# A change to a kernel

A Trainium2 kernel in raw Bass. Each change is traced through the code before it is run; then its result is given, and at the end why.

## The inputs

From the reference program:

~~~python
kernel_name = 'mk_seq_postln_d1_jaxref_r8_c4c50a'
~~~

The reference program's inputs, by name, type and shape:

~~~text
L0_attn_x: float32 [2, 1024, 256]
L0_attn_w_aq: float32 [4, 4, 256, 128]
L0_attn_w_ak: float32 [4, 256, 128]
L0_attn_w_av: float32 [4, 256, 128]
L0_attn_w_ao: float32 [4, 4, 128, 256]
L0_ffn_gate_w: float32 [256, 64]
L0_ffn_bias: float32 [64]
L0_ffn_w_gate: float32 [64, 256, 96]
L0_ffn_w_up: float32 [64, 256, 96]
L0_ffn_w_down: float32 [64, 96, 256]
L0_ffn_ws_gate: float32 [256, 96]
L0_ffn_ws_up: float32 [256, 96]
L0_ffn_ws_down: float32 [96, 256]
~~~

## The kernel

This version passes the check below. Parts that the changes do not touch are left out, as marked.

~~~python
from contextlib import ExitStack
import numpy as np
import concourse.bass as bass
from concourse import mybir
ALU = mybir.AluOpType
ACT = mybir.ActivationFunctionType
AX_X = mybir.AxisListType.X
F32 = mybir.dt.float32
F32R = mybir.dt.float32r
BF16 = mybir.dt.bfloat16
U32 = mybir.dt.uint32
P = 128
B, T, M = 2, 1024, 256
G, H, D = 4, 4, 128
NT = T // P
TILES = B * NT
MC = M // P
HD = H * D
NEG = -1e30
EPS = 1e-5
E, K, F = 64, 6, 96
EG, KG = 8, 4
SCALE = 2.5
CAP = 2 * (256 * K // E)
PAIRS = E // 2
HOMES = 28
BEFORE_ROUTING = 7
SLOT_CUTS = (0, 2, 8, 14, 20, 26, PAIRS)
SLOT_CHUNKS = len(SLOT_CUTS) - 1
CHUNK_AT = {n: g for g, n in enumerate(SLOT_CUTS[:-1])}
EB = 6
TURNS = 3
TABLES = 2 * TURNS
HALF = P // 2
TOKENS = B * T
TABLE = TOKENS + P
FINAL = 8
PER_ROW = TOKENS // P // FINAL
W_AT, T_AT, ROW = M, M + E, M + E + 4
FAR = 1.0e5
ABOVE, GONE = 1e30, -3e38
SLOTS = E * HALF
USED = HALF + CAP
BLANKS = 4
UNITS = TILES * G
HEADS = UNITS * H
PTB = 3
LAG = 2
RING = 3
XB = 4
QB = 3
VF = 2
VS = NT - VF
PRE_BANKS = 8
BLOCKS = ["K", 0, 1, 2, 3, "V"]
CHUNK = 4
CHUNKS = TILES // CHUNK
CW = CHUNK * P
HT = T // CW
SETS = 3
HIGH_AT = {("xt", 2): ["V"], ("projv", 1): ["K"], ("projv", 2): [0], ("proj", 0, "K", 1, 0): [1],
           ("proj", 0, 0, 0, 0): [2], ("proj", 0, 0, 1, 0): [3]}
LOW_AT = {("xt", 2): ["V"], ("projv", 1): ["K"], ("projv", 2): [0], ("proj", 0, "K", 1, 0): [1],
          ("proj", 0, 0, 1, 0): [2], ("proj", 0, 1, 1, 0): [3]}
MISC_AT = ("projv", CHUNK)
BLOCKS_IN_TURN = ["V", "K", 0, 1, 2, 3]
def blocks(u):
    return u // G % NT + 1
BETWEEN = [
    (("htlo",), -2, (None, 0, 0, None)),
    (("pick", 1), -2, (None, 0, 0, None)),
    (("sd",), -2, (None, 1, 1, None)),
    (("pick", 2), -2, (None, 1, 1, None)),
    (("pick", 3), -2, (None, 1, 1, None)),
    (("zadd",), -2, (None, 2, 2, None)),
    (("pick", 4), -2, (None, 2, 2, None)),
    (("pick", 5), -2, (None, 2, 2, None)),
    (("pick", 6), -2, (1, 3, 3, 0)),
    (("pick", 7), -2, (1, 3, 3, 1)),
    (("count",), -2, (2, 4, 4, 2)),
    (("fit",), -2, (3, 5, 5, 2)),
    (("place",), -2, (4, 5, 5, 4)),
    (("scat", 0), -2, (5, 6, 6, 5)),
    (("outproj",), -1, (6, 7, 6, 6)),
    (("yadd",), -1, (7, 8, 7, 7)),
    (("scat", 1), -2, (9, 9, 9, 6)),
    (("norm",), -1, (9, 9, 8, 8)),
    (("x1t",), -1, (10, 10, 9, 9)),
    (("x1lo",), -1, (11, 11, 10, 9)),
    (("scat", 2), -2, (13, 13, 13, 7)),
    (("rtr",), -1, (12, 12, 11, 10)),
    (("sig",), -1, (13, 13, 12, 10)),
    (("shared",), -1, (14, 14, 12, 10)),
    (("pick", 0), -1, (15, 15, 13, 11)),
    (("ht",), -1, (15, 15, 13, 12)),
    (("htlo",), -1, (None, None, 14, 12)),
    (("pick", 1), -1, (None, None, 14, 13)),
    (("sd",), -1, (None, None, 15, 13)),
    (("zadd",), -1, (None, None, 15, 13)),
    (("pick", 2), -1, (None, None, 14, 13)),
    (("pick", 3), -1, (None, None, 14, 14)),
    (("pick", 4), -1, (None, None, 15, 14)),
    (("pick", 5), -1, (None, None, 15, 15)),
]
def projections():
    seq = [("xt", i) for i in range(CHUNK)] + [("projv", i) for i in range(CHUNK)]
    for c in range(CHUNKS):
        for name in BLOCKS[:-1]:
            if c % HT and name == "K":
                seq += [("tab", c, t) for t in range(2)] if c < HT else []
            for a in range(2):
                if c == 0 and name == "K" and a == 0:
                    seq += [("tab", 0, t) for t in range(2)]
                seq += [("proj", c, name, a, z) for z in range(2)] + [("rope", c, name, a)]
                if a == 0 and name != "K" and c + 1 < CHUNKS:
                    seq.append(("xt", (c + 1) * CHUNK + name))
                if (c, name, a) == (CHUNKS - 1, 1, 1):
                    seq += [("qsplit", 0), ("qsplit", 1)]
                if c == 2 and a == 1 and name != "K":
                    seq.append(("ksplit", 0, name))
            if name != "K" and c >= 1:
                seq.append(("projv", c * CHUNK + name))
    return seq
KSPLIT_AT = [14, 16, 18, 20]
K_LOAD_AT = [(8, 2), (9, 2), (10, 2), (11, 2)]
BLANK_AT = [(c, name, 0, 1) for c in range(CHUNKS) for name in (0, 2)]
def schedule():
    seq, waiting = [], []
    def product():
        u, j = waiting.pop(0)
        seq.append(("pv", u, j))
        if j == blocks(u) - 1:
            seq.append(("omul", u))
            if 0 <= u - NT * G + 1 < G:
                seq.append(("vsplit", u - NT * G + 1))
    def lagging(n):
        u, h = divmod(n, H)
        for j in range(-(-h * blocks(u) // H), -(-(h + 1) * blocks(u) // H)):
            seq.append(("ptrans", u, j))
            waiting.append((u, j))
            if len(waiting) > LAG:
                product()
            yield j
    def drain(below):
        while waiting and waiting[0][0] < below:
            product()
    def misc(i, at):
        out = []
        for step, ahead, heads in BETWEEN:
            tile = i + ahead
            if heads[min(i % NT, len(heads) - 1)] != at or not 0 <= tile < TILES:
                continue
            out.append((step[0], tile) + step[1:])
        return out
    late = H + 1
    for n in range(HEADS):
        u, h = divmod(n, H)
        i, g = divmod(u, G)
        seq.append(("score", u, h))
        if h == 0 and 1 <= u < UNITS - 1:
            seq.append(("qsplit", u + 1))
        before = n - late
        first = True
        if before >= 0:
            for _ in lagging(before):
                if first:
                    seq.append(("exp", u, h))
                first = False
        if first:
            seq.append(("exp", u, h))
        if (g, h) == (1, 2):
            drain(i * G)
        if h == 1 and u in KSPLIT_AT:
            seq.append(("ksplit", 1, KSPLIT_AT.index(u)))
        seq += misc(i, n % (G * H))
    p = TILES - 1
    seq += [("pick", p - 1, 6), ("pick", p - 1, 7), ("count", p - 1), ("fit", p - 1), ("place", p - 1)]
    seq += [("scat", p - 1, n) for n in range(3)]
    for m in range(HEADS - late, HEADS):
        for _ in lagging(m):
            pass
    drain(UNITS)
    seq += [(s, p) for s in ("outproj", "yadd", "norm", "x1t", "x1lo", "rtr", "sig")] + [("pick", p, n) for n in range(8)]
    seq += [("count", p), ("fit", p), ("place", p)] + [("scat", p, n) for n in range(3)]
    seq += [(s, p) for s in ("shared", "ht", "htlo", "sd", "zadd")]
    return seq
PRE_RINGED = ("xt", "tab", "proj", "projv")
RINGED = ("ptrans", "outproj", "x1t", "rtr", "ht", "count", "sd")
def ring_places(seq):
    places, turns, m, n = {}, [0] * (PRE_BANKS + RING), 0, 0
    for s in seq:
        if s[0] in PRE_RINGED:
            r = 4 + m % 4 if s in LAST else m % PRE_BANKS
            m += 1
        elif s[0] in RINGED:
            r = PRE_BANKS + n % RING
            n += 1
        else:
            continue
        places[s] = (r, turns[r])
        turns[r] += 1
    return places
def both_stages():
    first, then = projections(), schedule()
    at = first.index(LAST[0])
    assert first[at:] == LAST
    seq = first[:at]
    for h, between in enumerate(((), LAST[:3], LAST[3:], ())):
        seq += then[2 * h:2 * h + 2] + list(between)
    return seq + then[2 * H:]
LAST = [("proj", CHUNKS - 1, 3, 1, 0), ("proj", CHUNKS - 1, 3, 1, 1), ("rope", CHUNKS - 1, 3, 1), ("projv", TILES - 1)]
SEQ = both_stages()
PLACE = ring_places(SEQ)
PRE_TURNS = [sum(r == n for r, _ in PLACE.values()) for n in range(PRE_BANKS)]
PT_AT = {s[1:]: n for n, s in enumerate(s for s in SEQ if s[0] == "ptrans")}
PT_ALL = len(PT_AT)
PS_AT = {k: n for n, k in enumerate(k for k in PT_AT if k[1] >= VF)}
PROJ_AT = {s: n for n, s in enumerate(s for s in SEQ if s[0] in ("proj", "projv"))}
PROJ_ALL = len(PROJ_AT)
ROPE_AT = {s[1:]: n for n, s in enumerate(s for s in SEQ if s[0] == "rope")}
NAMES = len(BLOCKS) - 1
def chunk_of(step):
    return step[1] // CHUNK if step[0] == "projv" else step[1]
def ropes_until(c, name):
    return ROPE_AT[(c, name, 1)] + 1
def build(nc, x, w_aq, w_ak, w_av, w_ao, gate_w, bias, w_gate, w_up, w_down, ws_gate, ws_up, ws_down,
          rope_cos, rope_sin, out):
    slot_rows = nc.dram_tensor("slot_rows", (E * HALF, ROW), F32, kind="Internal").ap()
    inverses = nc.dram_tensor("inverses", (2, P * H), F32, kind="Internal").ap()
    qk_rows = nc.dram_tensor("qk_rows", (NAMES * HD, TOKENS), F32, kind="Internal").ap()
    v_rows = nc.dram_tensor("v_rows", (VS * P, G * D), F32, kind="Internal").ap()
    sums = nc.dram_tensor("sums", (TABLES * TABLE, M), F32, kind="Internal").ap()
    xf = x.rearrange("b t m -> (b t) m")
    of = out.rearrange("b t m -> (b t) m")
    with ExitStack() as ctx:
        def sb(name, shape, dt, where=ctx):
            return where.enter_context(nc.sbuf_tensor(name, shape, dt))
        def sem(name):
            return ctx.enter_context(nc.semaphore(name))
# ... lines 240 to 259 left out
        att = ExitStack()
# ... lines 261 to 268 left out
        pre = ExitStack()
        w_two = sb("w_two", [P, 6, 2, HD * MC], F32R, pre)
        prods = [sb(f"prods{n}", [P, 2, 2, CW], F32, pre) for n in range(2)] + prods
        v_out = sb("v_out", [P, HD], F32, pre)
        tab_raw = sb("tab_raw", [P, 2, NT, D // 2], F32, pre)
        tab = sb("tab", [P, 2, T], F32, pre)
        xt_hi = sb("xt_hi", [P, 2, MC, CW], F32R, pre)
        xt_lo = sb("xt_lo", [P, 2, MC, CW], F32R, pre)
        pre.close()
        q_raw = sb("q_raw", [P, QB, HD], F32, att)
        qt_hi = sb("qt_hi", [P, 2, HD], F32R, att)
        qt_lo = sb("qt_lo", [P, 2, HD], F32R, att)
        probs = sb("probs", [P, 2, H, T], F32, att)
        whole = ExitStack()
        pt = sb("pt", [P, PTB, HD], F32, whole)
        whole.close()
        pt_hi = sb("pt_hi", [P, PTB, HD], F32R, att)
        pt_lo = sb("pt_lo", [P, PTB, HD], F32R, att)
        ot = sb("ot", [P, G, HD], F32, att)
        x1t_hi = sb("x1t_hi", [P, MC, P], F32R, att)
        x1t_lo = sb("x1t_lo", [P, MC, P], F32R, att)
        wo = sb("wo", [P, G * H, M], F32, att)
        inv_row = sb("inv_row", [P, 2, HD], F32, att)
        y_sb = sb("y_sb", [P, M], F32, att)
        z_sb = sb("z_sb", [P, M], F32, att)
        ht_hi = sb("ht_hi", [F, P], F32R, att)
        ht_lo = sb("ht_lo", [F, P], F32R, att)
        sig = sb("sig", [P, E + F], F32, att)
        hid = sb("hid", [P, F], F32, att)
        biased = sb("biased", [P, E], F32, att)
# ... lines 299 to 302 left out
        fits = sb("fits", [P, E], F32, att)
        ahead = sb("ahead", [P, E], F32, att)
        inv_t = sb("inv_t", [P, 2, 32], F32, att)
        stats = sb("stats", [P, 6], F32, att)
# ... lines 307 to 310 left out
        v_sb.append(sb("v1", [P, G, VF, D], F32, att))
        x_sb = sb("x_sb", [P, XB, M], F32, att)
# ... lines 313 to 326 left out
        exp = ExitStack()
# ... lines 328 to 347 left out
        s_ps = ctx.enter_context(nc.psum_tensor("s_ps", [P, 2, T], F32))
        o_ps = ctx.enter_context(nc.psum_tensor("o_ps", [P, 512], F32))
        ring = ctx.enter_context(nc.psum_tensor("ring", [P, RING, 512], F32))
# ... lines 351 to 369 left out
        x_loaded = [sem(f"x_loaded{n}") for n in range(XB)]
# ... lines 371 to 397 left out
        o_ready = sem("o_ready")
        attn_ready = sem("attn_ready")
        var_ready = sem("var_ready")
# ... lines 401 to 436 left out
        def score_cols(n):
            few = blocks(n // H) <= 4
            start = 512 * (n // 2 % 2) if few else 0
            return slice(start, start + blocks(n // H) * P)
        def scores_used(n):
            few = blocks(n // H) <= 4 and (n < 2 or blocks((n - 2) // H) <= 4)
            return n - 3 if few else n - 1
        GATE_UP = 2 * 2 * MC * F
        def gate_up_weights(n, e, c):
            return wexp[:, n % HOMES, 0:GATE_UP].rearrange("p (e a c f) -> p e a c f", e=2, a=2, c=MC)[:, e, :, c, :]
        def down_weights(n, e):
            return wexp[0:F, n % HOMES, GATE_UP + e * M:GATE_UP + (e + 1) * M]
        def bytes_of(*tiles):
            return sum(int(np.prod(z.shape[1:])) * 4 for z in tiles)
        def weights(tile, name):
            if name == "V":
                return tile.rearrange("p (h c d) -> p c h d", h=H, c=MC)
            return tile.rearrange("p (c z x) -> p c z x", c=MC, z=2)
        def by_halves(tile, name, raw):
            if name == "V":
                return tile
            if raw:
                return tile.rearrange("p (h y d) -> p y h d", h=H, d=D // 2)
            return tile.rearrange("p (y h d) -> p y h d", h=H, d=D // 2)
# ... lines 461 to 465 left out
        def load_k(eng, b, g):
            for z in range(2):
                eng.dma_start(kt_lo[b][z * D // 2:(z + 1) * D // 2, g, :].bitcast(F32),
                              rows_of[0, z, g * D // 2:(g + 1) * D // 2, b * T:(b + 1) * T]).then_inc(k_loaded, 16)
        def rope_done(eng, c, name):
            for n in range(2 * SETS):
                eng.wait_ge(rope_stored[n], 16 * len(range(n // 2, ropes_until(c, name), SETS)))
        PASSES = ((0, 0), (0, 1), (1, 0))
        PROJ_PASSES = [(xp, wp, c) for xp, wp in ((0, 0), (1, 0), (0, 1)) for c in range(MC)]
        def read(eng, step):
            r, turn = PLACE[step]
            eng.wait_ge(ring_read[r], turn + 1)
        def reader(ins, step):
            ins.then_inc(ring_read[PLACE[step][0]], 1)
        def bank(step):
            r = PLACE[step][0]
            if r < 4:
                return s_ps[:, r // 2, r % 2 * 512:r % 2 * 512 + 512]
            return o_ps[:, :] if r == 4 else ring[:, (r - 5) % RING, :]
        def wide(ap, n):
            return ap.rearrange("p (a x) -> p a x", a=1).to_broadcast([P, n, ap.shape[1]])
        def used(eng, semaphore, n):
            if n > 0:
                eng.wait_ge(semaphore, n)
        def x_bank(n):
            return s_ps[:, 0, n % 2 * 512:n % 2 * 512 + MC * P]
        def gate_bank(n):
            return s_ps[:, 1, n % 2 * 512:n % 2 * 512 + 2 * F]
        def hidden_bank(n):
            return (o_ps[0:F, 0:P], ring[0:F, 2, 0:P])[n % 2]
        def down_bank(n):
            return ring[:, n % 2, 0:M]
        def sum_rows(c):
            if c % 2 == 1:
                return fsum[:, c, 0, :]
            return (ring[:, 0, :], ring[:, 1, :], ring[:, 2, :], o_ps[:, :])[c // 2]
# ... lines 502 to 506 left out
        def _(sp):
            def load_x(n):
                i = n % TILES
                sp.dma_start(x_sb[:, n % XB, :], xf[i * P:(i + 1) * P, :]).then_inc(x_loaded[n % XB], 16)
            load_x(0)
            load_x(1)
# ... lines 513 to 533 left out
            def load_v(g):
                sp.dma_start(v[:, g, 1, :, :].bitcast(F32),
                             v_rows[:, g * D:(g + 1) * D].rearrange("(n p) d -> p n d", p=P)
                             ).then_inc(v_loaded[g % 2], 16)
            def load_pair(n):
                k = n % HOMES
                for a, w in enumerate((w_gate, w_up)):
                    dst = wexp[:, k, 0:GATE_UP].rearrange("p (e a y) -> p e a y", e=2, a=2)[:, :, a, :]
                    sp.dma_start(dst, w[2 * n:2 * n + 2, :, :].rearrange("e (p c) f -> p e (c f)", c=MC)
                                 ).then_inc(experts_loaded[k], 16)
                sp.dma_start(wexp[0:F, k, GATE_UP:].rearrange("f (e m) -> f e m", e=2),
                             w_down[2 * n:2 * n + 2, :, :].rearrange("e f m -> f e m")
                             ).then_inc(experts_loaded[k], 16)
            homes = [0]
            def load_homes(*left, most=HOMES):
                there = min(bytes_of(*left) // bytes_of_home, HOMES, homes[0] + most)
                for n in range(homes[0], there):
                    load_pair(n)
                homes[0] = max(homes[0], there)
            def blank_sums(i):
                sp.dma_start(table_rows[i * P:(i + 1) * P, 1:, :],
                             blank[:, 0:M].rearrange("p (a r) -> p a r", a=1).to_broadcast([P, TABLES - 1, M])
                             ).then_inc(experts_blank, 16)
# ... lines 557 to 560 left out
            for s in SEQ:
# ... lines 562 to 583 left out
                if s == ("score", 1, 0):
                    sp.wait_ge(xt_ready, TILES)
                    load_x(TILES - 1 + XB)
                    sp.wait_ge(proj_ready, PROJ_ALL)
                if s[0] == "x1t":
                    sp.wait_ge(var_ready, s[1] + 1)
                    if s[1] + XB < TILES:
                        load_x(TILES + s[1] + XB)
                    for i in range(s[1] + 1 if s[1] else 0, min(s[1] + 2, TILES)):
                        blank_sums(i)
                if s[0] == "ptrans" and s[2] == 0:
# ... lines 595 to 600 left out
                    sp.wait_ge(inv_stored, 64 * (u + 1))
                    used(sp, o_ready, u - 1)
                    sp.dma_start(inv_row[:, u % 2, :],
                                 inverses[u % 2:u % 2 + 1, :].to_broadcast([P, P * H])
                                 ).then_inc(inv_loaded[u % 2], 16)
                if s[0] == "omul" and 11 * G <= s[1] < UNITS - G:
                    sp.wait_ge(scores_ready, HEADS // B)
                    sp.wait_ge(pv_done, PT_ALL // B)
                    load_homes(kt[0], v_sb[0], most=1)
                for g in range(G):
                    if s == ("ptrans", UNITS - G + g, 0 if g else NT - 1):
                        sp.wait_ge(scores_ready, HEADS - H * (G - 1 - g))
                        load_homes(kt[0], v_sb[0], *[kt[1][:, 0, :, :]] * (g + 1))
                if s == ("omul", UNITS - 2):
                    sp.wait_ge(pv_done, PT_AT[(UNITS - 2, blocks(UNITS - 2) - 1)] + 1)
                    load_homes(kt[0], v_sb[0], kt[1], *[v[:, 0, :, :, :]] * (G - 1))
                if s == ("outproj", TILES - 1):
                    sp.wait_ge(pv_done, PT_ALL)
                    load_homes(kt[0], v_sb[0], kt[1], v, q_raw, qt_hi, qt_lo, probs, pt_hi, pt_lo, most=BEFORE_ROUTING)
                if s[0] == "zadd":
                    i = s[1]
                    read(sp, ("sd", i))
                    sp.dma_start(sums[i * P:(i + 1) * P, :], z_sb[:, :]).then_inc(z_stored, 16)
            sp.wait_ge(attn_ready, TILES)
            sp.wait_ge(srow_loaded[1], 16)
            load_homes(kt[0], v_sb[0], kt[1], v, q_raw, qt_hi, qt_lo, probs, pt_hi, pt_lo, ot)
            sp.wait_ge(z_stored, 16 * TILES)
            for n in range(HOMES, PAIRS):
                sp.wait_ge(dn_ready, SLOT_CUTS[2] + 4 * (n - HOMES))
                load_pair(n)
            for n in range(TURNS):
                sp.wait_ge(erow_sent[n], 16 * len(range(n, PAIRS, TURNS)))
            for c in range(FINAL):
# ... lines 634 to 640 left out
        def _(pool):
            own = [0]
            def link(ins):
                own[0] += 1
                ins.then_inc(pool_own, 1)
                pool.wait_ge(pool_own, own[0])
# ... lines 647 to 675 left out
            for s in SEQ:
# ... lines 677 to 689 left out
                    u = s[1]
                    pool.wait_ge(q_hi_ready, u + 1)
                    pool.tensor_tensor(qt_lo[:, u % 2, :], q_raw[:, u % QB, :], qt_hi[:, u % 2, :].bitcast(F32),
                                       ALU.subtract).then_inc(q_ready, 1)
                if s[0] == "vsplit":
                    g = s[1]
                    pool.wait_ge(v_later_hi, g + 1)
                    pool.tensor_tensor(v[:, g, 1, :, :], v[:, g, 1, :, :].bitcast(F32), v[:, g, 0, :, :].bitcast(F32),
                                       ALU.subtract).then_inc(v_later, 1)
                if s[0] == "yadd":
                    pool.wait_ge(var_ready, s[1] + 1)
                    pool.tensor_tensor(rstd[:, :], var_eps[:, :], minus_half[:, :], ALU.pow).then_inc(rstd_ready, 1)
                if s[0] == "exp" and 1 <= s[1] <= G and s[2] == 1:
                    g = s[1] - 1
                    pool.wait_ge(proj_ready, PROJ_ALL)
                    pool.dma_start(wo[:, g * H:(g + 1) * H, :], w_ao[g].rearrange("h d m -> d h m")
                                   ).then_inc(wo_loaded, 16)
                if s[0] == "scat":
                    i, part = s[1:]
                    if i == part == 0:
                        pool.wait_ge(blank_stored, 16 * (SLOTS // P // BLANKS))
                    if part == 0:
                        pool.wait_ge(placed, i + 1)
                    for k in range(2 * part, 2 * part + 2):
# ... lines 714 to 716 left out
                        ).then_inc(scattered[i % 2], 16)
            pool.wait_ge(experts_blank, 16 * (TILES + 1))
            pool.wait_ge(z_stored, 16 * TILES)
            for n in range(PAIRS):
                if n in CHUNK_AT:
# ... lines 722 to 733 left out
        def _(act):
            def split(hi, raw):
                return act.activation(hi, raw, ACT.Copy)
            def load_q(u):
                i, g = divmod(u, G)
                rope_done(act, i // CHUNK, g)
                for z in range(2):
                    src = rows_of[1 + g, z, :, i * P:(i + 1) * P].rearrange("(h d) t -> d h t", h=H)
                    act.dma_start(q_raw[z * D // 2:(z + 1) * D // 2, u % QB, :].rearrange("d (h t) -> d h t", h=H), src
                                  ).then_inc(q_loaded[u % QB], 16)
            for s in SEQ:
# ... lines 745 to 809 left out
                if kind == "exp":
# ... lines 811 to 813 left out
                    if u < 2:
                        act.wait_ge(proj_ready, PROJ_ALL if u else PROJ_AT[("proj", CHUNKS - 1, 2, 1, 1)] + 1)
                    else:
                        act.wait_ge(ptrans_ready, PT_AT[(u - 2, blocks(u - 2) - 1)] + 1)
                        act.wait_ge(inv_ready, u - 1)
                    act.activation(probs[:, u % 2, h, 0:blocks(u) * P], s_ps[:, n % 2, score_cols(n)], ACT.Exp,
# ... lines 820 to 838 left out
                if kind == "rtr":
                    act.wait_ge(rtr_ready, s[1] + 1)
                    if s[1] >= 1:
                        act.wait_ge(picked, s[1])
                    act.activation(sig[:, :], bank(s)[:, 0:E + F], ACT.Exp, scale=-1.0).then_inc(exp_ready, 1)
                if kind == "ht":
                    act.wait_ge(ht_ready, s[1] + 1)
# ... lines 846 to 850 left out
            for n in range(2):
                act.wait_ge(scattered[n], 8 * K * TILES)
            def load_slots(g):
                a, b = SLOT_CUTS[g:g + 2]
                act.dma_start(srow[:, a:b, :], slot_rows[a * P:b * P, :].rearrange("(n p) r -> p n r", p=P)
                              ).then_inc(srow_loaded[g], 16)
            for g in range(3):
                load_slots(g)
            act.wait_ge(z_stored, 16 * TILES)
            def slots_in(n):
                act.wait_ge(st_ready, n + 1)
                used(act, gu_ready, n - 1)
                act.activation(sxt[:, n % 2, :, :], x_bank(n).rearrange("p (c s) -> p c s", c=MC),
                               ACT.Copy).then_inc(sxt_ready, 1)
            def gate_sig(n):
                act.wait_ge(gu_ready, n + 1)
                used(act, hid_e_ready, n - 1)
                act.activation(gsig[:, n % 2, :], gate_bank(n)[:, 0:F], ACT.Sigmoid).then_inc(gsig_ready, 1)
            def rows_out(n):
                act.wait_ge(dn_ready, n + 1)
                if n in CHUNK_AT:
                    act.wait_ge(slots_known, CHUNK_AT[n] + 1)
                used(act, erow_sent[(n - EB) % TURNS], 16 * ((n - EB) // TURNS + 1))
                act.activation(erow[:, n % EB, :], down_bank(n), ACT.Copy, scale=slot_w[:, n:n + 1]
                               ).then_inc(erow_ready, 1)
# ... lines 876 to 893 left out
        def _(pe):
            def begin(step):
                r, turn = PLACE[step]
                if turn >= 1:
                    pe.wait_ge(ring_read[r], turn)
                elif r >= PRE_BANKS:
                    pe.wait_ge(ring_read[r - RING], PRE_TURNS[r - RING])
            pe.wait_ge(ident_ready, 1)
            for s in SEQ:
# ... lines 903 to 907 left out
                if kind == "xt":
                    i = s[1]
                    pe.wait_ge(x_loaded[i % XB], 16 * (i // XB + 1))
                    xc = x_sb[:, i % XB, :].rearrange("t (p c) -> t c p", c=MC)
                    for c in range(MC):
# ... lines 913 to 921 left out
                if kind in ("proj", "projv"):
# ... lines 923 to 925 left out
                    read(pe, ("xt", s[1] if name == "V" else c * CHUNK + CHUNK - 1))
                    pe.wait_ge(whi_ready, BLOCKS_IN_TURN.index(name) + 1)
                    for turn, (xp, wp, m) in enumerate(PROJ_PASSES):
                        if wp == 1 and m == 0:
                            pe.wait_ge(wlo_ready, BLOCKS_IN_TURN.index(name) + 1)
                        xs, ws = (xt_hi, xt_lo)[xp][:, c % 2, m, :], weights(w_two[:, n, wp, :], name)[:, m, :, :]
                        if name == "V":
# ... lines 933 to 970 left out
                if kind == "pv":
# ... lines 972 to 974 left out
                    if g == 0 and j == blocks(u) - 1 and (i < NT or j < VF):
                        read(pe, ("projv", i))
                    if j == VF and i == NT + VF:
                        pe.wait_ge(v_later, g + 1)
                    if j == 0 and u >= 1:
                        pe.wait_ge(o_ready, u)
                    if n == 0:
                        pe.wait_ge(ring_read[4], PRE_TURNS[4])
                    first, last = j == 0, j == blocks(u) - 1
                    if j < VF:
                        ins = pe.matmul(o_ps[:, :], v_sb[i // NT][:, g, j, :], pt[:, n % PTB, :], start=first, stop=last)
                    else:
                        for vp, pp in PASSES:
                            ins = pe.matmul(o_ps[:, :], v[:, g, vp, j - VF, :], (pt_hi, pt_lo)[pp][:, n % PTB, :],
                                            start=False, stop=(last and vp == 1))
                    ins.then_inc(pv_done, 1)
                if kind == "outproj":
                    i = s[1]
                    pe.wait_ge(wo_loaded, 16 * G)
                    for h in range(G * H):
                        if h % H == 0:
                            pe.wait_ge(o_ready, G * i + h // H + 1)
                        ins = pe.matmul(bank(s)[:, 0:M], ot[:, h // H, (h % H) * P:(h % H + 1) * P], wo[:, h, :],
                                        start=(h == 0), stop=(h == G * H - 1))
                    ins.then_inc(attn_ready, 1)
                if kind == "x1t":
                    i = s[1]
                    pe.wait_ge(x1_ready, i + 1)
                    xc = row[:, i % 2, 0:M].rearrange("t (p c) -> t c p", c=MC)
                    for c in range(MC):
                        ins = pe.transpose(bank(s)[:, c * P:(c + 1) * P], xc[:, c, :], ident[:, :])
                    ins.then_inc(x1t_ready, 1)
                if kind == "rtr":
                    read(pe, ("x1t", s[1]))
                    pe.wait_ge(wmisc_lo_ready, 2)
                    for c in range(MC):
# ... lines 1011 to 1030 left out
            def slots_t(n):
                if n in CHUNK_AT:
                    pe.wait_ge(srow_loaded[CHUNK_AT[n]], 16)
                used(pe, sxt_ready, n - 1)
                xc = srow[:, n, 0:M].rearrange("t (p c) -> t c p", c=MC)
                for c in range(MC):
                    ins = pe.transpose(x_bank(n)[:, c * P:(c + 1) * P], xc[:, c, :], ident[:, :])
                ins.then_inc(st_ready, 1)
            def gate_up(n):
                pe.wait_ge(experts_loaded[n % HOMES], 48 * (n // HOMES + 1))
                pe.wait_ge(sxt_ready, n + 1)
                used(pe, hid_e_ready, n - 1)
                for e in range(2):
                    half = slice(e * HALF, (e + 1) * HALF)
                    for c in range(MC):
                        ins = pe.matmul(gate_bank(n)[half, :], sxt[:, n % 2, c, half], gate_up_weights(n, e, c),
                                        start=(c == 0), stop=(c == MC - 1))
                ins.then_inc(gu_ready, 1)
            def hidden_t(n):
                pe.wait_ge(hid_e_ready, n + 1)
                used(pe, hid_t_ready, n - 1)
                pe.transpose(hidden_bank(n), hid_e[:, n % 2, :], ident[:, :]).then_inc(htr_ready, 1)
            def down(n):
                pe.wait_ge(hid_t_ready, n + 1)
                used(pe, erow_ready, n - 1)
                for e in range(2):
                    half = slice(e * HALF, (e + 1) * HALF)
                    ins = pe.matmul(down_bank(n)[half, :], hid_t[:, n % 2, half], down_weights(n, e),
                                    start=True, stop=True)
                ins.then_inc(dn_ready, 1)
# ... lines 1061 to 1079 left out
        def _(dve):
            def low(lo, raw, hi):
                return dve.tensor_tensor(lo, raw, hi.bitcast(F32), ALU.subtract)
            links = [0]
            def later(ins):
                links[0] += 1
                ins.then_inc(dve_own, 1)
            def settled():
                dve.wait_ge(dve_own, links[0])
            def after(ins):
                later(ins)
                settled()
            def each(ap, n):
                return ap.rearrange("p (x a) -> p x a", a=1).to_broadcast([P, ap.shape[1], n])
            for s in SEQ:
                if s == ("score", 0, 0):
                    dve.wait_ge(const_ready, 2)
                for name in LOW_AT.get(s, []):
                    n = BLOCKS.index(name)
                    dve.wait_ge(whi_ready, BLOCKS_IN_TURN.index(name) + 1)
                    low(by_halves(w_two[:, n, 1, :], name, False), by_halves(w_raw[:, n, :], name, True),
                        by_halves(w_two[:, n, 0, :], name, False)).then_inc(wlo_ready, 1)
# ... lines 1102 to 1140 left out
                if kind == "ptrans" and s[2] == 0:
                    u = s[1]
                    dve.wait_ge(probs_ready, H * (u + 1))
                    used(dve, inv_stored, 64 * (u - 1))
                    after(dve.reciprocal(inv_sum[:, u % 2, 0:H], row_sum[:, u % 2, :]))
                    dve.transpose(inv_t[:, u % 2, :], inv_sum[:, u % 2, :]).then_inc(inv_ready, 1)
                if kind == "ptrans" and s[2] >= VF:
                    n = PT_AT[s[1:]]
                    dve.wait_ge(p_hi_ready, PS_AT[s[1:]] + 1)
                    reader(low(pt_lo[:, n % PTB, :], bank(s), pt_hi[:, n % PTB, :]), s)
                if kind == "omul":
                    u = s[1]
                    i, g = divmod(u, G)
                    dve.wait_ge(inv_loaded[u % 2], 16 * (u // 2 + 1))
                    dve.wait_ge(pv_done, PT_AT[(u, blocks(u) - 1)] + 1)
                    if i >= 1:
                        dve.wait_ge(attn_ready, i)
                    if u == 0:
                        dve.wait_ge(v_stored, 16 * VS)
                    dve.tensor_tensor(ot[:, g, :], o_ps[:, :], inv_row[:, u % 2, :], ALU.mult).then_inc(o_ready, 1)
                if kind == "yadd":
                    i, s = s[1], ("outproj", s[1])
                    dve.wait_ge(attn_ready, i + 1)
                    if i == 0:
                        dve.wait_ge(wo_loaded, 16 * G)
                    n = TILES + i
                    dve.wait_ge(x_loaded[n % XB], 16 * (n // XB + 1))
                    reader(dve.tensor_tensor(y_sb[:, :], bank(s)[:, 0:M], x_sb[:, n % XB, :], ALU.add), s)
                    read(dve, s)
                    after(dve.bn_stats(stats[:, :], y_sb[:, :]))
                    after(dve.bn_aggr(mean_var[:, :], stats[:, :]))
                    dve.tensor_scalar(var_eps[:, :], mean_var[:, 1:2], EPS, None, ALU.add).then_inc(var_ready, 1)
                if kind == "norm":
                    i = s[1]
                    dve.wait_ge(rstd_ready, i + 1)
                    if i >= 2:
                        dve.wait_ge(scattered[i % 2], 16 * K * (i // 2))
                    dve.tensor_scalar(row[:, i % 2, 0:M], y_sb[:, :], mean_var[:, 0:1], rstd[:, 0:1],
                                      ALU.subtract, ALU.mult).then_inc(x1_ready, 1)
                    after(dve.tensor_scalar(token[:, :], token[:, :], float(P), None, ALU.add))
                    dve.tensor_copy(row[:, i % 2, T_AT:T_AT + 1], token[:, :])
                if kind == "x1lo":
                    s = ("x1t", s[1])
                    dve.wait_ge(x1t_hi_ready, s[1] + 1)
                    reader(low(x1t_lo[:, :, :], bank(s)[:, 0:MC * P].rearrange("p (c t) -> p c t", c=MC),
                               x1t_hi[:, :, :]), s)
                if kind == "sig":
# ... lines 1188 to 1250 left out
                if kind == "place":
# ... lines 1252 to 1257 left out
                    dve.tensor_scalar(slot_u[:, i % 2, :], slot8[:, :], -1.0, float(SLOTS), ALU.mult, ALU.add
                                      ).then_inc(placed, 1)
            dve.wait_ge(placed, TILES)
            dve.tensor_copy(dve_cell[:, :], slot8[:, 0:1]).then_inc(attention_left, 1)
            links[0] = 0
            def step(ins):
                links[0] += 1
                ins.then_inc(exp_own, 1)
                dve.wait_ge(exp_own, links[0])
            def slots_of(g):
                a, b = SLOT_CUTS[g:g + 2]
                flat = srow[:, :, :].rearrange("p n r -> p (n r)")
                dve.wait_ge(srow_loaded[g], 16)
                for e in range(2):
                    half, first = slice(e * HALF, (e + 1) * HALF), a * ROW + W_AT + 2 * a + e
                    dve.tensor_copy(slot_w[half, a:b], flat[half, first:first + (b - a - 1) * (ROW + 2) + 1:ROW + 2])
                step(dve.scalar_tensor_tensor(goal_u[:, a:b], srow[:, a:b, T_AT], spare[:, 0:1], row_base[:, a:b],
                                              ALU.min, ALU.add))
                dve.tensor_copy(dve_cell[:, :], spare[:, :]).then_inc(slots_known, 1)
            def gated(n):
                dve.wait_ge(gsig_ready, n + 1)
                used(dve, htr_ready, n - 1)
                step(dve.tensor_tensor(gact[:, n % 2, :], gate_bank(n)[:, 0:F], gsig[:, n % 2, :], ALU.mult))
                dve.tensor_tensor(hid_e[:, n % 2, :], gate_bank(n)[:, F:], gact[:, n % 2, :], ALU.mult
                                  ).then_inc(hid_e_ready, 1)
            def hidden_in(n):
                dve.wait_ge(htr_ready, n + 1)
                used(dve, dn_ready, n - 1)
                dve.tensor_copy(hid_t[:, n % 2, :], hidden_bank(n)).then_inc(hid_t_ready, 1)
# ... lines 1287 to 1293 left out
            links[0] = 0
            def add(ins):
                links[0] += 1
                ins.then_inc(fin_own, 1)
                dve.wait_ge(fin_own, links[0])
            def shift(c):
                dve.wait_ge(frs_ready, c + 1)
                dve.scalar_tensor_tensor(nmr[:, c, :], fmv[:, c, :, 0], -1.0, frs[:, c, :], ALU.mult, ALU.mult
                                         ).then_inc(nmr_ready, 1)
            def spread(c):
                for r in range(PER_ROW):
                    ins = dve.bn_stats(fstats[:, r, :], sum_rows(c)[:, r * M:(r + 1) * M])
                add(ins)
                for r in range(PER_ROW):
                    ins = dve.bn_aggr(fmv[:, c, r, :], fstats[:, r, :])
                add(ins)
                dve.tensor_scalar(fve[:, c, :], fmv[:, c, :, 1], EPS, None, ALU.add).then_inc(fvar_ready, 1)
            for c in range(1, FINAL, 2):
                dve.wait_ge(fsum_loaded[c], 16 * TABLES)
# ... lines 1313 to 1321 left out
_INS = ["L0_attn_x", "L0_attn_w_aq", "L0_attn_w_ak", "L0_attn_w_av", "L0_attn_w_ao", "L0_ffn_gate_w", "L0_ffn_bias",
        "L0_ffn_w_gate", "L0_ffn_w_up", "L0_ffn_w_down", "L0_ffn_ws_gate", "L0_ffn_ws_up", "L0_ffn_ws_down"]
def rope_tables():
    half = D // 2
    freqs = np.power(10000.0, -np.arange(half) / half).astype(np.float32)
    angles = (np.arange(T, dtype=np.float32)[:, None] * freqs[None, :]).astype(np.float64)
    scale = float(D) ** -0.25
    return (np.cos(angles) * scale).astype(np.float32), (np.sin(angles) * scale).astype(np.float32)
def kernel(**inputs):
# ... lines 1331 to 1336 left out
    for name, a in [(n, np.ascontiguousarray(inputs[n])) for n in _INS] + [("rope_cos", cos), ("rope_sin", sin)]:
        arrays[f"in_{name}_dram"] = a
        args.append(nc.dram_tensor(f"in_{name}_dram", a.shape, _mybir.dt.from_np(a.dtype), kind="ExternalInput").ap())
    args.append(nc.dram_tensor("out_0_dram", (B, T, M), F32, kind="ExternalOutput").ap())
# ... lines 1341 to 1344 left out
~~~

## The check

Each version is built for the chip and then run in the instruction-level simulator with its race detector on. The run must end, and the outputs must be finite and agree with the reference within bounds. A version can fail by a data race, a semaphore race, a deadlock, NaN or inf, wrong values, a read of memory that it has not written, or a refusal by the build. The simulator fills memory that was never written with NaN and refuses most reads of bytes that still belong to an earlier tile. The race detector takes semaphore waits and drains, with what follows from them, as order. Queue order serves between TensorE's matmuls and transposes, except in the row-tile case below; on another engine it does not order a compute instruction's write after an earlier compute instruction's read, whatever the distance. It also counts as data races, when nothing orders them, two engines on one PSUM bank and 32-partition quadrant, reads included; two matmuls from different row tiles of one tiling mode into one bank and quadrant; and two Pool instructions in which different Q7 cores both read or both write the same 16 partitions, the cores being counted from each operand's start partition. A wait on an engine's compute instruction covers its earlier compute instructions. Most reads of SBUF or PSUM bytes last written under another tensor's name are refused, padding included.

## Change 1, to the kernel above

~~~diff
--- before.py
+++ after.py
@@ -102,6 +102,7 @@
     (("pick", 4), -1, (None, None, 15, 14)),
     (("pick", 5), -1, (None, None, 15, 15)),
 ]
+OF_LAST_GROUP = ("outproj", "yadd")
 def projections():
     seq = [("xt", i) for i in range(CHUNK)] + [("projv", i) for i in range(CHUNK)]
     for c in range(CHUNKS):
@@ -122,15 +123,28 @@
                 seq.append(("projv", c * CHUNK + name))
     return seq
 KSPLIT_AT = [14, 16, 18, 20]
+WO_AT = [("exp", 1, 1), ("exp", 1, 3), ("exp", 2, 0), ("exp", 2, 2)]
 K_LOAD_AT = [(8, 2), (9, 2), (10, 2), (11, 2)]
 BLANK_AT = [(c, name, 0, 1) for c in range(CHUNKS) for name in (0, 2)]
 def schedule():
-    seq, waiting = [], []
+    seq, waiting, normed = [], [], []
+    def outward(ahead):
+        for unit in list(normed):
+            u, age, steps = unit
+            unit[1] = age + ahead
+            while steps and steps[0][1] <= unit[1]:
+                seq.append((steps.pop(0)[0], u))
+            if not steps:
+                normed.remove(unit)
     def product():
+        outward(1)
         u, j = waiting.pop(0)
         seq.append(("pv", u, j))
         if j == blocks(u) - 1:
             seq.append(("omul", u))
+            if u % G < G - 1:
+                at = 3 if blocks(u) > 2 else 2
+                normed.append([u, 0, [("outproj", at), ("yadd", at + 1)]])
             if 0 <= u - NT * G + 1 < G:
                 seq.append(("vsplit", u - NT * G + 1))
     def lagging(n):
@@ -145,13 +159,15 @@
         while waiting and waiting[0][0] < below:
             product()
     def misc(i, at):
-        out = []
         for step, ahead, heads in BETWEEN:
             tile = i + ahead
             if heads[min(i % NT, len(heads) - 1)] != at or not 0 <= tile < TILES:
                 continue
-            out.append((step[0], tile) + step[1:])
-        return out
+            if step[0] in OF_LAST_GROUP:
+                outward(UNITS)
+                seq.append((step[0], tile * G + G - 1))
+                continue
+            seq.append((step[0], tile) + step[1:])
     late = H + 1
     for n in range(HEADS):
         u, h = divmod(n, H)
@@ -172,7 +188,7 @@
             drain(i * G)
         if h == 1 and u in KSPLIT_AT:
             seq.append(("ksplit", 1, KSPLIT_AT.index(u)))
-        seq += misc(i, n % (G * H))
+        misc(i, n % (G * H))
     p = TILES - 1
     seq += [("pick", p - 1, 6), ("pick", p - 1, 7), ("count", p - 1), ("fit", p - 1), ("place", p - 1)]
     seq += [("scat", p - 1, n) for n in range(3)]
@@ -180,7 +196,9 @@
         for _ in lagging(m):
             pass
     drain(UNITS)
-    seq += [(s, p) for s in ("outproj", "yadd", "norm", "x1t", "x1lo", "rtr", "sig")] + [("pick", p, n) for n in range(8)]
+    outward(UNITS)
+    seq += [(s, UNITS - 1) for s in OF_LAST_GROUP]
+    seq += [(s, p) for s in ("norm", "x1t", "x1lo", "rtr", "sig")] + [("pick", p, n) for n in range(8)]
     seq += [("count", p), ("fit", p), ("place", p)] + [("scat", p, n) for n in range(3)]
     seq += [(s, p) for s in ("shared", "ht", "htlo", "sd", "zadd")]
     return seq
@@ -284,7 +302,7 @@
         whole.close()
         pt_hi = sb("pt_hi", [P, PTB, HD], F32R, att)
         pt_lo = sb("pt_lo", [P, PTB, HD], F32R, att)
-        ot = sb("ot", [P, G, HD], F32, att)
+        ot = sb("ot", [P, 2, HD], F32, att)
         x1t_hi = sb("x1t_hi", [P, MC, P], F32R, att)
         x1t_lo = sb("x1t_lo", [P, MC, P], F32R, att)
         wo = sb("wo", [P, G * H, M], F32, att)
@@ -614,14 +632,14 @@
                 if s == ("omul", UNITS - 2):
                     sp.wait_ge(pv_done, PT_AT[(UNITS - 2, blocks(UNITS - 2) - 1)] + 1)
                     load_homes(kt[0], v_sb[0], kt[1], *[v[:, 0, :, :, :]] * (G - 1))
-                if s == ("outproj", TILES - 1):
+                if s == ("outproj", UNITS - 1):
                     sp.wait_ge(pv_done, PT_ALL)
                     load_homes(kt[0], v_sb[0], kt[1], v, q_raw, qt_hi, qt_lo, probs, pt_hi, pt_lo, most=BEFORE_ROUTING)
                 if s[0] == "zadd":
                     i = s[1]
                     read(sp, ("sd", i))
                     sp.dma_start(sums[i * P:(i + 1) * P, :], z_sb[:, :]).then_inc(z_stored, 16)
-            sp.wait_ge(attn_ready, TILES)
+            sp.wait_ge(attn_ready, UNITS)
             sp.wait_ge(srow_loaded[1], 16)
             load_homes(kt[0], v_sb[0], kt[1], v, q_raw, qt_hi, qt_lo, probs, pt_hi, pt_lo, ot)
             sp.wait_ge(z_stored, 16 * TILES)
@@ -696,11 +714,11 @@
                     pool.wait_ge(v_later_hi, g + 1)
                     pool.tensor_tensor(v[:, g, 1, :, :], v[:, g, 1, :, :].bitcast(F32), v[:, g, 0, :, :].bitcast(F32),
                                        ALU.subtract).then_inc(v_later, 1)
-                if s[0] == "yadd":
-                    pool.wait_ge(var_ready, s[1] + 1)
+                if s[0] == "yadd" and s[1] % G == G - 1:
+                    pool.wait_ge(var_ready, s[1] // G + 1)
                     pool.tensor_tensor(rstd[:, :], var_eps[:, :], minus_half[:, :], ALU.pow).then_inc(rstd_ready, 1)
-                if s[0] == "exp" and 1 <= s[1] <= G and s[2] == 1:
-                    g = s[1] - 1
+                if s in WO_AT:
+                    g = WO_AT.index(s)
                     pool.wait_ge(proj_ready, PROJ_ALL)
                     pool.dma_start(wo[:, g * H:(g + 1) * H, :], w_ao[g].rearrange("h d m -> d h m")
                                    ).then_inc(wo_loaded, 16)
@@ -989,13 +1007,12 @@
                                             start=False, stop=(last and vp == 1))
                     ins.then_inc(pv_done, 1)
                 if kind == "outproj":
-                    i = s[1]
+                    u = s[1]
                     pe.wait_ge(wo_loaded, 16 * G)
-                    for h in range(G * H):
-                        if h % H == 0:
-                            pe.wait_ge(o_ready, G * i + h // H + 1)
-                        ins = pe.matmul(bank(s)[:, 0:M], ot[:, h // H, (h % H) * P:(h % H + 1) * P], wo[:, h, :],
-                                        start=(h == 0), stop=(h == G * H - 1))
+                    pe.wait_ge(o_ready, u + 1)
+                    for h in range(H):
+                        ins = pe.matmul(bank(s)[:, 0:M], ot[:, u % 2, h * P:(h + 1) * P], wo[:, u % G * H + h, :],
+                                        start=(h == 0), stop=(h == H - 1))
                     ins.then_inc(attn_ready, 1)
                 if kind == "x1t":
                     i = s[1]
@@ -1153,20 +1170,25 @@
                     i, g = divmod(u, G)
                     dve.wait_ge(inv_loaded[u % 2], 16 * (u // 2 + 1))
                     dve.wait_ge(pv_done, PT_AT[(u, blocks(u) - 1)] + 1)
-                    if i >= 1:
-                        dve.wait_ge(attn_ready, i)
+                    used(dve, attn_ready, u - 1)
                     if u == 0:
                         dve.wait_ge(v_stored, 16 * VS)
-                    dve.tensor_tensor(ot[:, g, :], o_ps[:, :], inv_row[:, u % 2, :], ALU.mult).then_inc(o_ready, 1)
+                    dve.tensor_tensor(ot[:, u % 2, :], o_ps[:, :], inv_row[:, u % 2, :], ALU.mult).then_inc(o_ready, 1)
                 if kind == "yadd":
-                    i, s = s[1], ("outproj", s[1])
-                    dve.wait_ge(attn_ready, i + 1)
-                    if i == 0:
+                    u, s = s[1], ("outproj", s[1])
+                    i, g = divmod(u, G)
+                    dve.wait_ge(attn_ready, u + 1)
+                    if u == 0:
                         dve.wait_ge(wo_loaded, 16 * G)
                     n = TILES + i
-                    dve.wait_ge(x_loaded[n % XB], 16 * (n // XB + 1))
-                    reader(dve.tensor_tensor(y_sb[:, :], bank(s)[:, 0:M], x_sb[:, n % XB, :], ALU.add), s)
+                    if g == 0:
+                        dve.wait_ge(x_loaded[n % XB], 16 * (n // XB + 1))
+                    else:
+                        read(dve, ("outproj", u - 1))
+                    reader(dve.tensor_tensor(y_sb[:, :], bank(s)[:, 0:M], y_sb[:, :] if g else x_sb[:, n % XB, :],
+                                             ALU.add), s)
                     read(dve, s)
+                if kind == "yadd" and u % G == G - 1:
                     after(dve.bn_stats(stats[:, :], y_sb[:, :]))
                     after(dve.bn_aggr(mean_var[:, :], stats[:, :]))
                     dve.tensor_scalar(var_eps[:, :], mean_var[:, 1:2], EPS, None, ALU.add).then_inc(var_ready, 1)
~~~

### Trace

1. Hunks in order:
 - `OF_LAST_GROUP`, `WO_AT`: new names. The four wo loads move to exp (1,1), (1,3), (2,0), (2,2).
 - `schedule`: `normed` and `outward` place outproj/yadd per unit after 2 or 3 (outproj) and 3 or 4 (yadd) products. Group 3 stays at the BETWEEN places, and the tail likewise.
 - `ot`: [P,G,HD] becomes [P,2,HD], 8192 to 4096 bytes.
 - SP: ("outproj", UNITS-1), and attn_ready up to UNITS.
 - Pool: rstd only for u % G == 3; wo load keyed by WO_AT.
 - PE outproj: four matmuls per unit into its ring bank, attn_ready per unit.
 - DVE omul: `used(dve, attn_ready, u - 1)`, ot[:, u % 2]. yadd accumulates into y_sb; statistics only at g = 3.

2. Does outproj(u-2) always precede omul(u) and pv(u+1,0) in SEQ, so that `used(dve, attn_ready, u - 1)` cannot hang? With blocks = 1, each product is one unit. outproj(0) is emitted at age 2, inside `product()` before pv(2), hence before omul(2). With blocks = 2, age 2 falls before pv(u+1,1). With blocks 3 to 8, age 3 falls no later than the last product of u+1. Group 3: `drain(i * G)` at head 6 of the next tile, then misc at 6 or 7 flushes with `outward(UNITS)` and emits outproj(4i+3). omul(4i+4) comes at head 9 or later, and omul(4i+5) later still. The outproj order is 0, 1, 2, 3, ..., so the attn_ready counts match. No cycle here.

3. Can yadd of group 0 of tile i overwrite y_sb before norm(i-1) reads it? norm sits at head 9, 9, 8, 8, .... For blocks = 1, pv(4i) needs three ptrans waiting: head 13. For blocks = 2, head 11. For blocks = 8, head 9, and yadd follows four products later, about head 11. So norm(i-1) is always earlier in SEQ. On DVE the write after the read needs a wait: `after(dve.tensor_scalar(token...))` follows the norm's read and is waited for, and a wait covers earlier instructions. Ordered.

4. Is the y_sb accumulation read after its write? For g > 0, `read(dve, ("outproj", u - 1))` waits on ring_read, which the previous yadd increments through `reader`; the trailing `read(dve, s)` waits again before bn_stats. In-place add reads and writes the same elements; at most one PSUM input (`bank(s)`), the other in SBUF. Legal.

5. ot slot reuse: omul(2) writes slot 0 after attn_ready ≥ 1, that is after outproj(0)'s last matmul. PE reads slot u % 2 after `o_ready` ≥ u+1. wo index u % G * H + h runs 0..15. Both close. x_sb: load_x at x1t waits var_ready i+1, later than group 0's yadd, which reads it.

6. Does shrinking ot move other buffers onto bytes still live from `pre`? `pre.close()` frees its region and the following att tensors begin at the same base. Offsets in pre:
 - w_two: 6·2·1024·4 = 49152, so 0..49152.
 - two prods of 8192: to 65536.
 - v_out: 65536..67584.
 - tab_raw: to 71680. tab: to 79872. xt_hi: to 88064. xt_lo: to 96256.

7. Offsets in att before the change: q_raw 6144, qt_hi to 10240, qt_lo to 14336, probs to 47104, pt_hi to 53248, pt_lo to 59392, ot 59392..67584, x1t_hi/lo to 69632, wo 69632..86016. So ot[:, 3, :], at 65536..67584, covered v_out exactly. This explains omul's `if u == 0: dve.wait_ge(v_stored, 16 * VS)`: the first write of ot waits for all six stores out of v_out.

8. After the change: ot 59392..63488, x1t_hi to 64512, x1t_lo to 65536, wo 65536..81920. v_out now lies under wo[:, 0:2, :], 2048 bytes, inside the first wo DMA (g = 0, 65536..69632).

9. Which waits order that DMA? At exp (1,1) Pool has `pool.wait_ge(proj_ready, PROJ_ALL)` and then `pool.dma_start(wo[:, g * H:(g + 1) * H, :], ...)`. proj_ready is PE's count: at PROJ_ALL the last projection matmuls are done. The last projv is tile 15, a later tile of batch 1 (VS = 6 tiles, 10 to 15, go through v_rows). Its bank has still to be evacuated into v_out, since neither DMA nor Pool can reach PSUM, and then v_out has to be stored to v_rows. Both come after that matmul, so PROJ_ALL being reached says nothing of either.

10. Does another printed line put Pool behind v_stored? The v_stored wait remains in omul(0) on DVE; Pool does not wait on DVE's omul before exp (1,1). In SEQ omul(0) comes at n = 13 or later, while exp (1,1) is n = 5. Pool lines 677 to 689 are left out, as are the evacuation and store of v_out; no wait there is shown. The old wo started at 69632, above v_out, so its load needed no such wait.

11. Consequence: the wo DMA's write of 65536..67584 is unordered with the store DMA's read of v_out. The Trainium skill's DMA page says that two DMAs are ordered only by waiting on the first one's completion semaphore.

12. Other moved buffers: v1 and x_sb also slide down by 4096. v1 is filled by projv of tiles 8 and 9 while xt_lo is live, to 96256. Its start depends on tensors in omitted lines (299 to 302, 307 to 310), so this cannot be settled; it could only add a second conflict. y_sb moves to 86016, over xt_hi; its first write waits `wo_loaded`, which follows PROJ_ALL.

13. Forecast: the schedule, ring counts and accumulation hold. The strongest fault is the first wo load landing on v_out while the last V tile may still be being stored from there. The detector needs only the missing order, so a data race is expected; wrong V values or a foreign-name read would be secondary. The doubt left is an unseen Pool wait.

Verdict before the run: it fails with a data race (chance of passing: 10 in 100).

### Result

The version read memory that it had not written, or went out of bounds.

~~~text
RuntimeError: Attempt to read data for sbuf tensor v1 (id: 71) accessed memory that's potentially conflicting with
  - xt_lo (line 255, 
~~~

## Trying a fix

A read of `v1` met bytes last written as `xt_lo`; line 255 is the `return` in `sb`, and the message is cut there. Step 12 saw `v1` slide but left it unsettled. From the common base, `xt_lo` spans 88064 to 96256. `projv` fills `v1` for tiles 8 and 9 while `xt` steps still write `xt_lo`, so `v1` must start at 96256 or above. It likely just did; `ot = sb("ot", [P, 2, HD], F32, att)` pulls it down by 4096. The same line puts `wo` at 65536, on `v_out`, as step 8 says. A repair can give back 4096 bytes before `wo`. Padding after `wo` would free only `v1`. The old shape of `ot` cures both and keeps the byte sums of `load_homes`; the rotation over `u % 2` remains.

~~~diff
--- before.py
+++ after.py
@@ -303,5 +303,5 @@
         pt_hi = sb("pt_hi", [P, PTB, HD], F32R, att)
         pt_lo = sb("pt_lo", [P, PTB, HD], F32R, att)
-        ot = sb("ot", [P, 2, HD], F32, att)
+        ot = sb("ot", [P, G, HD], F32, att)
         x1t_hi = sb("x1t_hi", [P, MC, P], F32R, att)
         x1t_lo = sb("x1t_lo", [P, MC, P], F32R, att)
~~~

All `att` tensors return to the addresses of the passing version: `wo` at 69632, `v1` 4096 higher. `ot[:, 2:4, :]` stays unused, and nothing reads it. The space total is the old one. The risk is in the earlier `wo` loads: groups 1 and 2 cover the halves of `tab` that the last `proj` steps read, and likely a left-out Pool wait orders them. The new ring turns are unproved by a run, but traced steps 2 to 5 hold, so passing is likelier. Chance of passing: 83 in 100.

The patched version deadlocked.

~~~text
DeadlockException: Deadlock detected!
simulate(): machine quiescent with 7 timeline(s) still parked — deadlock:
  Core 0: ACT waits for PE, PE waits for ACT.
  Core 0: ACT is stuck at I-3603 (EventSemaphore, just before kernel.py:754): ptrans_ready (Sem168) is 141 and must be >= 142. PE I-8986 (Matmult, kernel.py:986) would add 1, but comes 4 instructions after I-8982, where PE is stuck; 146 more instructions would add to it.
  Core 0: PE is stuck at I-8982 (EventSemaphore, just before kernel.py:986): ring_read8 (Sem136) is 68 and must be >= 69. ACT I-3629 (Activation, kernel.py:848) would add 1, but comes 16 instructions after I-3603, where ACT is stuck; 75 more instructions would add to it.
[cut]
~~~

### A second try, on top of the first

The first fault is gone; a deadlock that it hid shows. ACT waits for `ptrans_ready` 142, which is `("ptrans", 31, 5)`, and PE is stuck before that transpose at `ring_read8` 69. Before it come 141 `ptrans` and 66 other ringed steps: 31 `outproj` and seven each of five kinds. Its ring number is 207, so it reuses the bank of 204, `("count", 6)`. At tile 8 `count` falls at head 2 and `fit`, its likely reader, at head 3, after both transposes. The change's `outward` puts `outproj` of unit 30 between those transposes, a third step in a ring of three; DVE cannot reach `fit`. The ACT line named is merely a next incrementer. Banks must be skipped until their reading step; moving one `outproj` would leave like places open.

~~~diff
--- before.py
+++ after.py
@@ -205,13 +205,20 @@
 PRE_RINGED = ("xt", "tab", "proj", "projv")
 RINGED = ("ptrans", "outproj", "x1t", "rtr", "ht", "count", "sd")
+READ_AT = {"outproj": "yadd", "x1t": "x1lo", "rtr": "shared", "ht": "htlo", "count": "fit", "sd": "zadd"}
 def ring_places(seq):
     places, turns, m, n = {}, [0] * (PRE_BANKS + RING), 0, 0
+    held = {}
     for s in seq:
+        held = {b: until for b, until in held.items() if until != s[:2]}
         if s[0] in PRE_RINGED:
             r = 4 + m % 4 if s in LAST else m % PRE_BANKS
             m += 1
         elif s[0] in RINGED:
+            while PRE_BANKS + n % RING in held:
+                n += 1
             r = PRE_BANKS + n % RING
             n += 1
+            if s[0] in READ_AT:
+                held[r] = (READ_AT[s[0]], s[1])
         else:
             continue
~~~

Every ring wait now points at a reader earlier in `SEQ`, and turns are counted per bank, so `begin`, `read` and `bank` stay consistent. One `outproj` and one other product are held at most, or `rtr` with `count` at the tail, so a third bank is always free. The readers of `rtr`, `ht`, `count` and `sd` are likely as mapped, but left-out lines hold them. Races that depended on the old rotation, or on the moved `wo` loads, remain the main doubt. Chance of passing: 77 in 100.

The patched version passed the check.

The passing run confirms both patches together; neither ran on a chip, nor did a run test `READ_AT` entry by entry. They cure both faults, but give up the 4096 bytes freed by `ot` and, while a bank is held, rotate over fewer banks. `READ_AT` guesses at left-out readers. "Banks must be skipped" is too strong: holding `outproj` of unit 30 back until `fit` would also open the found cycle. "would leave like places open" was not shown.

## Why change 1 failed

For the first message the rule comes from the check's text: most reads of bytes last written under another tensor's name are refused. The `att` tensors allocated after `pre.close()` start at the base that `pre` used, so only offsets protect `v1`, and the 4096 bytes of the old `ot` kept it clear of `xt_lo`. `projv` fills `v1` in chunk 2, while `seq.append(("xt", (c + 1) * CHUNK + name))` still issues tiles 12 to 15, so the two may not share bytes; which read of `v1` was the first to fail is not shown. The repair puts `v1` back, and is a cure. A chip would be harmed (not run): the bytes really are shared, so part of V would be replaced by low parts of x, finite and wrong.

The second fault follows from `begin`: a product waits until the previous product in its bank has been read. With `RING = 3` in plain rotation, at most two other ringed steps may stand between a product and its reading step, unless that read can be reached without the next one. Before the change, two transposes stood between `("count", 6)` and `("fit", 6)` and filled that room exactly. That `fit` is the reading step of `count` is inferred, since the line of that read is left out.

The trace in hindsight. Step 12 reached the place and left it: "this cannot be settled; it could only add a second conflict". It did not set down the printed sum. `v1` starts at 91160 plus the hidden sizes. To clear `xt_lo` those would need 5096 bytes, while the printed tensors from `y_sb` to `stats` are 24 to 1024 bytes. The change moves `v1` by exactly its own size, so it deserved first rank.

Step 12 also left `x_sb` under suspicion. `x_sb` began, after the change, where `v1` began in the passing kernel, a place already free of `pre`.

Step 2 concluded "No cycle here" from the order of `outproj` and `omul`, and step 13 held that the ring counts were sound. Neither counted the ringed steps between `count` and `fit` once `outproj` fell among them; the second run showed the cycle.

Step 13 also named the wrong kind of failure. It expected a data race and called a foreign-name read secondary, but the foreign-name read of `v1` is what the run reported.

Steps 7 and 8 have sound arithmetic: `wo[:, 0:2, :]` did cover `v_out`. Whether that was the race of step 11 stays open, since it depends on left-out Pool lines and no run reported it. The patched version does not have that overlap: `wo` starts at 69632 again.

To carry over. When a tensor shrinks in a region that reuses a closed one, add up the new offset of every later tensor that is written while the old region is still in use, and check each against every buffer of the old region that is still live then. When a change adds steps to a ring of banks, count for every product that is read late how many ringed steps now stand before its read.
